# A change to a kernel

A Trainium2 kernel in Tile for eight cores. Each change is traced through the code before it is run; then its result is given, and at the end why.

## The inputs

From the reference program:

~~~python
kernel_name = 'mk_decoder_postln_d1_seqx_r8_7f679b'
~~~

The reference program's inputs, by name, type and shape, before any split over the cores:

~~~text
x: bfloat16 [16, 64, 256]
ctx_2048: bfloat16 [16, 64, 256]
L0_attn_Wq: bfloat16 [256, 256]
L0_attn_Wk: bfloat16 [256, 256]
L0_attn_Wv: bfloat16 [256, 256]
L0_attn_Wo: bfloat16 [256, 256]
L0_xattn_Wq: bfloat16 [64, 64]
L0_xattn_bq: bfloat16 [64]
L0_xattn_Wk: bfloat16 [64, 64]
L0_xattn_bk: bfloat16 [64]
L0_xattn_Wv: bfloat16 [64, 64]
L0_xattn_bv: bfloat16 [64]
L0_xattn_Wo: bfloat16 [64, 64]
L0_xattn_bo: bfloat16 [64]
L0_ffn_rms_weight: bfloat16 [256]
L0_ffn_router_w: bfloat16 [256, 8]
L0_ffn_w_gate: bfloat16 [8, 256, 128]
L0_ffn_w_up: bfloat16 [8, 256, 128]
L0_ffn_w_down: bfloat16 [8, 128, 256]
L0_ffn_sw_gate: bfloat16 [256, 128]
L0_ffn_sw_up: bfloat16 [256, 128]
L0_ffn_sw_down: bfloat16 [128, 256]
~~~

## The kernel

This version passes the check below.

~~~python
import numpy as np
import ml_dtypes
from concourse import mybir
from concourse.libnrt import ArmIdentity
from concourse.replica_groups import get_cc_xor_peer_info
BF = mybir.dt.bfloat16
F32 = mybir.dt.float32
ALU = mybir.AluOpType
ACTF = mybir.ActivationFunctionType
ALL = ("core_a", "core_b", "hbm")
def input_shard_spec():
    return {
        "x": (ALL, None, None),
        "ctx_2048": (ALL, None, None),
    }
def _tables():
    p = np.arange(128)
    rot = np.zeros((128, 128), np.float32)
    for o in range(128):
        g, c = o // 8, o % 8
        if c < 4:
            rot[o, g * 8 + c + 4] = -1.0
        else:
            rot[o, g * 8 + c - 4] = 1.0
    par = ((p[:, None] // 16) % 2 == np.arange(2)[None, :]).astype(np.float32)
    m16 = (p[:, None] // 8 == np.arange(16)[None, :]).astype(np.float32)
    half = (p[:, None] // 64 == np.arange(2)[None, :]).astype(np.float32)
    masks = np.concatenate([par, half, m16], axis=1).astype(np.float32)
    c1 = np.concatenate([np.eye(128, dtype=np.float32), rot.T], axis=1).astype(ml_dtypes.bfloat16)
    inv = 1.0 / 10000.0 ** (np.arange(0, 8, 2, dtype=np.float32) / np.float32(8))
    f = np.arange(256, dtype=np.float32)[None, :] * inv[p % 4].astype(np.float32)[:, None]
    cs = np.stack([np.cos(f).reshape(128, 2, 128), np.sin(f).reshape(128, 2, 128)], axis=2)
    return masks, c1, cs.reshape(128, 512).astype(ml_dtypes.bfloat16)
def kernel(tc, ins, outs):
    nc = tc.nc
    out = outs[0]
    V, S, G, T, SP = nc.vector, nc.scalar, nc.gpsimd, nc.tensor, nc.sync
    tm, t1, t2 = _tables()
    mdram = nc.inline_tensor(tm, name="masktab")
    c1dram = nc.inline_tensor(t1, name="rottab")
    csdram = nc.inline_tensor(t2, name="cstab")
    with (
        tc.sbuf_pool(name="w", bufs=1) as wp,
        tc.sbuf_pool(name="pt", bufs=3) as ptp,
        tc.psum_pool(name="pa", bufs=2) as pa,
        tc.psum_pool(name="pz", bufs=1) as pz,
        tc.psum_pool(name="pb", bufs=3) as pb,
    ):
        tiles = {}
        def sb(shape, dt, name):
            if name not in tiles:
                tiles[name] = wp.tile(shape, dt, name=name)
            return tiles[name]
        def ps(shape, dt=F32):
            return pb.tile(shape, dt, name="ps")
        xb = sb([128, 256], BF, "xb")
        wq = sb([128, 2, 256], BF, "wq")
        wk = sb([128, 2, 256], BF, "wk")
        wv = sb([128, 2, 256], BF, "wv")
        wo = sb([128, 2, 256], BF, "wo")
        masks = sb([128, 20], F32, "masks")
        c1 = sb([128, 256], BF, "c1")
        cs = sb([128, 512], BF, "cs")
        ctx = sb([128, 256], BF, "ctx")
        wdup = sb([128, 4, 64], BF, "wdup")
        rows = sb([4, 128], BF, "rows")
        brow = sb([1, 2, 2, 128], BF, "brow")
        rwb = sb([128, 2, 8], BF, "rwb")
        wg = sb([128, 2, 9, 128], BF, "wg")
        wu = sb([128, 2, 9, 128], BF, "wu")
        wd = sb([128, 9, 256], BF, "wd")
        ident = sb([128, 128], BF, "ident")
        warm = sb([128, 512], BF, "warm")
        vaug = sb([128, 16, 17], BF, "vaug")
        vxa = sb([128, 2, 16, 9], BF, "vxa")
        ident32 = sb([128, 128], F32, "ident32")
        rw32 = sb([128, 2, 8], F32, "rw32")
        eps5 = sb([128, 1], F32, "eps5")
        ones1 = sb([128, 1], BF, "ones1")
        rec_all = sb([128, 48], F32, "rec_all")
        nhalf = sb([128, 2], F32, "nhalf")
        rT = c1[:, 128:256]
        par, half, m16 = masks[:, 0:2], masks[:, 2:4], masks[:, 4:20]
        def wsrc(k):
            return ins["L0_attn_W" + k][:, :].rearrange("(a p) i -> p a i", p=128)
        mine = sb([128, 256], BF, "mine")
        with tc.manual_schedule():
            V.memset(warm[:], 0.0)
            SP.dma_start(out=wq[:], in_=wsrc("q"))
            S.dma_start(out=xb[:], in_=ins["x"][:, :, :].rearrange("b s d -> (b s) d"))
            SP.dma_start(out=wk[:], in_=wsrc("k"))
            S.preload_act_table_set("natural_log_exp_and_others")
            SP.dma_start(out=wv[:], in_=wsrc("v"))
            SP.dma_start(out=masks[:], in_=mdram[:, :])
            def wdup_dma(j, k):
                SP.dma_start(
                    out=wdup[:, j, :], in_=ins["L0_xattn_W" + k][:, :].unsqueeze(0).to_broadcast([2, 64, 64])
                )
            wdup_dma(0, "k")
            SP.dma_start(out=c1[:], in_=c1dram[:, :])
            SP.dma_start(out=ctx[:], in_=ins["ctx_2048"][:, :, :].rearrange("b s d -> (b s) d"))
            SP.dma_start(out=wo[:], in_=wsrc("o"))
            SP.dma_start(out=cs[:], in_=csdram[:, :])
            wdup_dma(2, "q")
            wdup_dma(1, "v")
            wdup_dma(3, "o")
            G.memset(ident[:], 1.0)
            G.affine_select(
                out=ident[:],
                in_=ident[:],
                compare_op=ALU.is_equal,
                fill=0.0,
                base=0,
                pattern=[[-1, 128]],
                channel_multiplier=1,
            )
            for dst, k in (
                (brow[0:1, 0, 0, :], "k"),
                (brow[0:1, 1, 0, :], "q"),
                (rows[0:1, :], "v"),
                (rows[1:2, :], "o"),
            ):
                G.dma_start(
                    out=dst.rearrange("p (b o) -> p b o", b=2),
                    in_=ins["L0_xattn_b" + k][:].unsqueeze(0).unsqueeze(0).to_broadcast([1, 2, 64]),
                )
            G.dma_start(out=rows[2:4, :], in_=ins["L0_ffn_rms_weight"][:].rearrange("(k d) -> k d", k=2))
            wbd = sb([128, 4, 128], BF, "wbd")
            def blockdiag(w0, w1):
                for b in range(2):
                    G.tensor_scalar(
                        out=wbd[:, w0:w1, b * 64 : b * 64 + 64],
                        in0=wdup[:, w0:w1, :],
                        scalar1=half[:, b : b + 1],
                        scalar2=1.0,
                        op0=ALU.mult,
                        op1=ALU.mult,
                    )
            G.memset(ones1[:], 1.0)
            blockdiag(0, 1)
            brv = brow[:].rearrange("p j r (g a c) -> p j r g a c", a=2, c=4)
            for a, sign in ((0, -1.0), (1, 1.0)):
                G.tensor_scalar(
                    out=brv[:, :, 1, :, a, :],
                    in0=brv[:, :, 0, :, 1 - a, :],
                    scalar1=sign,
                    scalar2=1.0,
                    op0=ALU.mult,
                    op1=ALU.mult,
                )
            G.memset(eps5[:], 1e-5)
            G.memset(vxa[:, :, :, 8:9], 1.0)
            G.memset(nhalf[:], -0.5)
            blockdiag(1, 4)
            SP.dma_start(out=rwb[:], in_=ins["L0_ffn_router_w"][:, :].rearrange("(k p) e -> p k e", p=128))
            for t, k in ((wg, "gate"), (wu, "up")):
                if k == "up":
                    SP.dma_start(out=wd[:, 0:8, :], in_=ins["L0_ffn_w_down"][:, :, :].rearrange("e p f -> p e f"))
                    SP.dma_start(out=wd[:, 8, :], in_=ins["L0_ffn_sw_down"][:, :])
                for dk in range(2):
                    SP.dma_start(
                        out=t[:, dk, 0:8, :],
                        in_=ins["L0_ffn_w_" + k][:, dk * 128 : (dk + 1) * 128, :].rearrange("e p f -> p e f"),
                    )
                SP.dma_start(
                    out=t[:, :, 8, :], in_=ins["L0_ffn_sw_" + k][:, :].rearrange("(k p) f -> p k f", p=128)
                )
            wrm = pa.tile([128, 2, 512], F32, name="st")
            for i, n in enumerate((512, 512, 512, 512, 128)):
                T.matmul(wrm[:, i % 2, 0:n], lhsT=warm[:, 0:128], rhs=warm[:, 0:n], start=True, stop=True)
            V.memset(vaug[:, :, 16:17], 1.0)
            xT = sb([128, 2, 128], BF, "xT")
            def wtrans(w, outs):
                for ik in range(2):
                    for a in range(2):
                        T.transpose(
                            outs[ik][:, a * 128 : (a + 1) * 128], w[:, a, ik * 128 : (ik + 1) * 128], ident[:]
                        )
            def proj(wt, i, p):
                for ik in range(2):
                    T.matmul(
                        p,
                        lhsT=wt[ik][:, i * 128 : (i + 1) * 128],
                        rhs=xT[:, ik, :],
                        start=ik == 0,
                        stop=ik == 1,
                    )
            wqT = sb([128, 2, 256], BF, "wqT")
            wkT = [sb([128, 256], BF, f"wkT{ik}") for ik in range(2)]
            wvT = sb([128, 2, 256], BF, "wvT")
            woT = sb([128, 2, 256], BF, "woT")
            qm = sb([128, 2, 2, 128], BF, "qm")
            kT = sb([128, 2, 128], BF, "kT")
            p = ps([128, 2, 256], BF)
            wtrans(wq, [p[:, 0], p[:, 1]])
            V.tensor_copy(
                out=wqT[:].rearrange("p k (i a c) -> p k i a c", i=2, a=2),
                in_=p[:].rearrange("p k (a i c) -> p k i a c", a=2, i=2),
            )
            p = ps([128, 2, 128], BF)
            for ik in range(2):
                T.transpose(p[:, ik, :], xb[:, ik * 128 : (ik + 1) * 128], ident[:])
            S.copy(out=xT[:], in_=p[:])
            pk = [ps([128, 256], BF), pa.tile([128, 256], BF, name="st")]
            wtrans(wk, pk)
            for ik, copy in ((0, V.tensor_copy), (1, S.copy)):
                copy(
                    out=wkT[ik][:].rearrange("p (i a c) -> p i a c", i=2, a=2),
                    in_=pk[ik][:].rearrange("p (a i c) -> p i a c", a=2, i=2),
                )
            q0, q1 = ps([128, 128]), ps([128, 128])
            wqTs = [wqT[:, 0], wqT[:, 1]]
            proj(wqTs, 0, q0[:])
            proj(wqTs, 1, q1[:])
            p2 = ps([128, 2, 128])
            for i in range(2):
                proj(wkT, i, p2[:, i, :])
            for pr in range(2):
                V.tensor_scalar(
                    out=qm[:, pr, 0, :], in0=q0[:], scalar1=par[:, pr : pr + 1], scalar2=None, op0=ALU.mult
                )
                S.mul(out=qm[:, pr, 1, :], in_=q1[:], mul=par[:, pr : pr + 1])
            pwv = pz.tile([128, 2, 256], BF, name="z")
            wtrans(wv, [pwv[:, 0], pwv[:, 1]])
            S.copy(out=kT[:], in_=p2[:])
            V.tensor_copy(out=wvT[:], in_=pwv[:])
            wxk = sb([128, 2, 128], BF, "wxk")
            wx2 = sb([128, 4, 128], BF, "wx2")
            cols = sb([128, 4], F32, "cols")
            colsb = sb([128, 4], BF, "colsb")
            wxp = ps([128, 256])
            T.matmul(wxp[:], lhsT=wbd[:, 0, :], rhs=c1[:], start=True, stop=True)
            kr = ps([128, 2, 256])
            def krope_bias(r):
                T.matmul(
                    kr[:, r, :],
                    lhsT=brow[0:1, 0, r, :],
                    rhs=ones1[0:1, :].to_broadcast([1, 256]),
                    start=r == 0,
                    stop=False,
                )
            krope_bias(0)
            S.copy(out=wxk[:].rearrange("p r o -> p (r o)"), in_=wxp[:])
            pts = sb([128, 2, 2, 4, 64], BF, "pts")
            sts = []
            for a in range(2):
                st = pa.tile([128, 2, 512], F32, name="st")
                for i in range(2):
                    for b in range(2):
                        for jj in range(2):
                            r = 32 * (2 * a + jj)
                            T.matmul(
                                st[b * 64 : b * 64 + 64, jj, i * 128 : i * 128 + 128],
                                lhsT=kT[r : r + 32, i, b * 64 : b * 64 + 64],
                                rhs=qm[r : r + 32, :, i, b * 64 : b * 64 + 64],
                                start=True,
                                stop=True,
                            )
                sts.append(st)
            for a, sl in ((0, slice(0, 2)), (1, slice(0, 1)), (1, slice(1, 2))):
                S.activation(
                    out=pts[:, a, sl, :, :].rearrange("p j h q -> p j (h q)"),
                    in_=sts[a][:, sl, 0:256],
                    func=ACTF.Exp,
                    scale=0.25,
                )
            p = ps([128, 256])
            for ik in range(2):
                T.matmul(p[:], lhsT=xT[:, ik, :], rhs=wvT[:, ik, :], start=ik == 0, stop=ik == 1)
            for a in range(2):
                sl = slice(8 * a, 8 * a + 8)
                V.tensor_copy(out=vaug[:, sl, 0:16], in_=p[:].rearrange("p (h d) -> p h d", h=16)[:, sl, :])
            krope_bias(1)
            wop = pz.tile([128, 2, 256], BF, name="z")
            wtrans(wo, [wop[:, 0], wop[:, 1]])
            V.tensor_copy(out=woT[:], in_=wop[:])
            pc = ps([128, 4])
            T.matmul(pc[:], lhsT=rows[:], rhs=ident[0:4, 0:4], start=True, stop=True)
            S.copy(out=colsb[:], in_=pc[:])
            S.copy(out=cols[:], in_=pc[:])
            S.preload_act_table_set("abs_reciprocal_sqrt_and_small")
            kr2 = sb([128, 2, 256], F32, "kr2")
            kx = sb([128, 256], BF, "kx")
            kmask = sb([128, 16, 256], BF, "kmask")
            R = {}
            def z1_init():
                R["z1"] = pz.tile([128, 256], F32, name="z")
                T.matmul(R["z1"][:], lhsT=ident[:], rhs=xb[:], start=True, stop=False)
            rec_s = rec_all[:, 0:16]
            on = sb([128, 16, 16], BF, "on")
            oT = sb([128, 2, 128], BF, "oT")
            def self_av():
                R["o"] = o = pa.tile([128, 16, 17], F32, name="st")
                for a in range(2):
                    for h in (0, 1, 4, 5, 2, 3, 6, 7):
                        for b in range(2):
                            sl = slice(b * 64, b * 64 + 64)
                            T.matmul(
                                o[sl, 8 * a + h, :],
                                lhsT=pts[sl, a, (h // 2) % 2, (h // 4) * 2 + h % 2, :],
                                rhs=vaug[sl, 8 * a + h, :],
                                start=True,
                                stop=True,
                            )
                V.reciprocal(out=rec_s, in_=o[:, :, 16])
            def self_norm(a):
                sl = slice(8 * a, 8 * a + 8)
                V.tensor_tensor(
                    out=on[:, sl, :],
                    in0=R["o"][:, sl, 0:16],
                    in1=rec_s[:, sl].unsqueeze(2).to_broadcast([128, 8, 16]),
                    op=ALU.mult,
                )
            def self_trans():
                R["pt"] = [pa.tile([128, 128], BF, name="st") for _ in range(2)]
                for a in range(2):
                    T.transpose(
                        R["pt"][a][:], on[:, 8 * a : 8 * a + 8, :].rearrange("p h d -> p (h d)"), ident[:]
                    )
            def self_out():
                S.copy(out=oT[:, 0, :], in_=R["pt"][0][:])
                S.copy(out=oT[:, 1, :], in_=R["pt"][1][:])
                for a in range(2):
                    T.matmul(R["z1"][:], lhsT=oT[:, a, :], rhs=woT[:, a, :], start=False, stop=a == 1)
            self_av()
            z1_init()
            for r in range(2):
                T.matmul(kr[:, r, :], lhsT=wxk[:, r, :], rhs=ctx[:], start=False, stop=r == 1)
            for _ in range(3):
                T.matmul(R["z1"][:], lhsT=warm[:, 0:128], rhs=warm[:, 0:256], start=False, stop=False)
            self_norm(0)
            self_norm(1)
            V.tensor_tensor(
                out=kr2[:].rearrange("p r (a t) -> p a r t", a=2),
                in0=kr[:].rearrange("p r (a t) -> p a r t", a=2),
                in1=cs[:].rearrange("p (a r t) -> p a r t", a=2, r=2),
                op=ALU.mult,
            )
            self_trans()
            wxp = pa.tile([128, 2, 512], F32, name="st")
            T.matmul(wxp[:, 0, 0:256], lhsT=wbd[:, 2, :], rhs=c1[:], start=True, stop=True)
            for a, w in enumerate((1, 3)):
                T.matmul(wxp[:, 0, 256 + a * 128 : 384 + a * 128], lhsT=wbd[:, w, :], rhs=ident[:], start=True, stop=True)
            self_out()
            S.copy(out=wx2[:].rearrange("p w o -> p (w o)"), in_=wxp[:, 0, :])
            G.tensor_tensor(out=kx[:], in0=kr2[:, 0, :], in1=kr2[:, 1, :], op=ALU.add)
            for j in range(6):
                G.tensor_scalar(
                    out=kmask[:, j, :],
                    in0=kx[:],
                    scalar1=m16[:, j : j + 1],
                    scalar2=1.0,
                    op0=ALU.mult,
                    op1=ALU.mult,
                )
            def kmask_v(j):
                V.tensor_scalar(
                    out=kmask[:, j, :], in0=kx[:], scalar1=m16[:, j : j + 1], scalar2=None, op0=ALU.mult
                )
            def ln_stats(zs, name):
                st = sb([128, len(zs), 6], F32, name + "_st")
                for i, z in enumerate(zs):
                    V.bn_stats(out=st[:, i, :], in_=z)
                mv = sb([128, 2], F32, name + "_mv")
                V.bn_aggr(out=mv[:], in_=st[:])
                return mv
            def rstd(mv, scale, bias, name):
                r = sb([128, 1], F32, name + "_rs")
                S.activation(
                    out=r[:], in_=mv[:, 1:2], func=ACTF.Abs_reciprocal_sqrt, bias=bias[:], scale=scale
                )
                return r
            def center(dst, z, mv):
                V.tensor_scalar(out=dst, in0=z, scalar1=mv[:, 0:1], scalar2=None, op0=ALU.subtract)
            def norm(dst, z, mv, r):
                V.tensor_scalar(
                    out=dst, in0=z, scalar1=mv[:, 0:1], scalar2=r[:], op0=ALU.subtract, op1=ALU.mult
                )
            def scaled(dst, zc, r):
                V.tensor_scalar(out=dst, in0=zc, scalar1=r[:], scalar2=None, op0=ALU.mult)
            x1h = sb([128, 256], BF, "x1h")
            zc1 = sb([128, 256], F32, "zc1")
            def ln1_stats():
                mv = ln_stats([R["z1"][:]], "ln1")
                r = rstd(mv, 1.0, eps5, "ln1")
                center(zc1[:, 128:256], R["z1"][:, 128:256], mv)
                norm(x1h[:, 0:128], R["z1"][:, 0:128], mv, r)
                R["mv1"] = mv
                return r
            r1 = ln1_stats()
            S.preload_act_table_set("natural_log_exp_and_others")
            def q_bias():
                R["q"] = []
                for _ in range(2):
                    qr = ps([128, 1, 2, 128])
                    for r in range(2):
                        T.matmul(
                            qr[:, 0, r, :],
                            lhsT=brow[0:1, 1, r, :],
                            rhs=ones1[0:1, :].to_broadcast([1, 128]),
                            start=r == 0,
                            stop=False,
                        )
                    R["q"].append(qr)
            q_bias()
            vp = pa.tile([128, 2, 128], F32, name="st")
            for st in range(2):
                T.matmul(vp[:, st, :], lhsT=ctx[:, st * 128 : st * 128 + 128], rhs=wx2[:, 2, :], start=True, stop=True)
            S.copy(out=vxa[:, :, :, 0:8], in_=vp[:].rearrange("p s (j c) -> p s j c", c=8))
            wrm2 = pa.tile([128, 512], F32, name="st")
            def spin2(n):
                for i in range(n):
                    T.matmul(wrm2[:], lhsT=warm[:, 0:128], rhs=warm[:], start=True, stop=True)
            spin2(3)
            x1l = sb([128, 256], BF, "x1l")
            qr2 = sb([128, 2, 2, 128], F32, "qr2")
            qx = sb([128, 256], BF, "qx")
            def tsl(tt):
                return slice(tt * 128, tt * 128 + 128)
            def qrope_mm(tt):
                for r in range(2):
                    T.matmul(R["q"][tt][:, 0, r, :], lhsT=wx2[:, r, :], rhs=x1h[:, tsl(tt)], start=False, stop=r == 1)
            def qrope_dve(tt):
                V.tensor_tensor(
                    out=qr2[:, tt, :, :].rearrange("p r t -> p (r t)"),
                    in0=R["q"][tt][:, 0, :, :].rearrange("p r t -> p (r t)"),
                    in1=cs[:, tt * 256 : tt * 256 + 256],
                    op=ALU.mult,
                )
                V.tensor_tensor(out=qx[:, tsl(tt)], in0=qr2[:, tt, 0, :], in1=qr2[:, tt, 1, :], op=ALU.add)
            def x1_low():
                center(zc1[:, 0:128], R["z1"][:, 0:128], R["mv1"])
                V.scalar_tensor_tensor(
                    out=x1l[:], in0=zc1[:], scalar=r1[:], in1=x1h[:], op0=ALU.mult, op1=ALU.subtract
                )
            qrope_mm(0)
            spin2(1)
            scaled(x1h[:, tsl(1)], zc1[:, tsl(1)], r1)
            qrope_dve(0)
            qrope_mm(1)
            spin2(2)
            qrope_dve(1)
            for j in range(6, 16):
                kmask_v(j)
            x1_low()
            wds = sb([128, 9], F32, "wds")
            wdm = sb([128, 9], F32, "wdm")
            wdc = sb([128, 9, 256], BF, "wdc")
            for sl in (slice(0, 4), slice(4, 9)):
                V.tensor_reduce(out=wds[:, sl], in_=wd[:, sl, :], op=ALU.add, axis=mybir.AxisListType.X)
                G.tensor_scalar(
                    out=wdm[:, sl], in0=wds[:, sl], scalar1=-1.0 / 256, scalar2=1.0, op0=ALU.mult, op1=ALU.mult
                )
            def wd_center(eng, e):
                eng.tensor_scalar(
                    out=wdc[:, e, :], in0=wd[:, e, :], scalar1=1.0, scalar2=wdm[:, e : e + 1], op0=ALU.mult, op1=ALU.add
                )
            for e in range(3, 9):
                wd_center(G, e)
            pxs, oxs = {}, {}
            def x_scores(n):
                tt, jg = n // 4, n % 4
                step = 2 if n in (0, 7) else 4
                sxs = {}
                for jj in range(4):
                    if jj == 0 or n == 0 and jj == 2:
                        shape = [128, 2 if n == 0 else 4, 2, 128]
                        sx = ps(shape) if n == 0 and jj == 0 else pa.tile(shape, F32, name="st")
                        base = jj
                    if jj % step == 0:
                        sxs[jj] = sx[:, jj - base : jj - base + step]
                    for st in range(2):
                        T.matmul(
                            sx[:, jj - base, st, :],
                            lhsT=kmask[:, jg * 4 + jj, st * 128 : st * 128 + 128],
                            rhs=qx[:, tsl(tt)],
                            start=True,
                            stop=True,
                        )
                px = ptp.tile([128, 4, 2, 128], BF, name="px")
                for j0 in range(0, 4, step):
                    S.activation(
                        out=px[:, j0 : j0 + step], in_=sxs[j0], func=ACTF.Exp, scale=float(1.0 / np.sqrt(8.0))
                    )
                pxs[n] = px
            def x_av(n):
                tt, jg = n // 4, n % 4
                if jg == 0 or n == 7:
                    R["ox"] = ps([128, 16 if tt == 0 else (4 if n == 7 else 12), 9])
                    R["ox0"] = 4 * jg
                o0 = jg * 4 - R["ox0"]
                oxs[tt, jg // 3 if tt == 1 else 0] = R["ox"]
                for jj in range(4):
                    for st in range(2):
                        T.matmul(
                            R["ox"][:, o0 + jj, :],
                            lhsT=pxs[n][:, jj, st, :],
                            rhs=vxa[:, st, jg * 4 + jj, :],
                            start=st == 0,
                            stop=st == 1,
                        )
            rec_x = rec_all[:, 16:48].rearrange("p (a j) -> p a j", a=2)
            onx = sb([128, 2, 128], BF, "onx")
            oTx = sb([128, 2, 128], BF, "oTx")
            st2 = sb([128, 2, 6], F32, "ln2_st")
            def x_norm(tt, part=0):
                j0, nj = (0, 16) if tt == 0 else ((0, 12), (12, 4))[part]
                ox, rec = oxs[tt, part], rec_x[:, tt, j0 : j0 + nj]
                V.reciprocal(out=rec, in_=ox[:, :, 8])
                V.tensor_tensor(
                    out=onx[:, tt, j0 * 8 : (j0 + nj) * 8].rearrange("p (j c) -> p j c", c=8),
                    in0=ox[:, :, 0:8],
                    in1=rec.unsqueeze(2).to_broadcast([128, nj, 8]),
                    op=ALU.mult,
                )
            def spin_z2(tt, n):
                for _ in range(n):
                    T.matmul(R["z2", tt][:], lhsT=warm[:, 0:128], rhs=warm[:, 0:128], start=False, stop=False)
            def x_trans(tt):
                pt = ps([128, 128], BF)
                T.transpose(pt[:], onx[:, tt, :], ident[:])
                V.tensor_copy(out=oTx[:, tt, :], in_=pt[:])
            def x_out(tt):
                T.matmul(R["z2", tt][:], lhsT=wx2[:, 3, :], rhs=oTx[:, tt, :], start=False, stop=True)
                V.bn_stats(out=st2[:, tt, :], in_=R["z2", tt][:])
            x_scores(0)
            x_scores(1)
            x_scores(2)
            def z2_init(tt, parts=(0, 1)):
                if 0 in parts:
                    z = pz.tile([128, 128], F32, name="z") if tt == 0 else ps([128, 128])
                    R["z2", tt] = z
                    T.matmul(z[:], lhsT=ident[:], rhs=x1h[:, tsl(tt)], start=True, stop=False)
                    T.matmul(
                        z[:], lhsT=wx2[:, 3, :], rhs=colsb[:, 0:1].to_broadcast([128, 128]), start=False, stop=False
                    )
                if 1 in parts:
                    z = R["z2", tt]
                    T.matmul(
                        z[:], lhsT=ident[:], rhs=colsb[:, 1:2].to_broadcast([128, 128]), start=False, stop=False
                    )
                    T.matmul(z[:], lhsT=ident[:], rhs=x1l[:, tsl(tt)], start=False, stop=False)
            x_av(0)
            x_scores(3)
            x_av(1)
            z2_init(0, (0,))
            x_scores(4)
            x_av(2)
            z2_init(0, (1,))
            x_scores(5)
            x_av(3)
            x_norm(0)
            V.tensor_copy(out=ident32[:], in_=ident[:])
            V.tensor_copy(out=rw32[:], in_=rwb[:])
            for e in range(3):
                wd_center(V, e)
            x_scores(6)
            x_av(4)
            x_scores(7)
            S.preload_act_table_set("silu_and_others")
            x_trans(0)
            z2_init(1)
            spin_z2(0, 2)
            x_out(0)
            x_av(5)
            x_av(6)
            x_norm(1, 0)
            spin_z2(1, 5)
            x_av(7)
            wrm3 = pa.tile([128, 2, 512], F32, name="st")
            def spin3(n):
                for i in range(n):
                    T.matmul(wrm3[:, i % 2, :], lhsT=warm[:, 0:128], rhs=warm[:], start=True, stop=True)
            spin3(2)
            x_norm(1, 1)
            cl = sb([128, 48], F32, "cl")
            bad = sb([128, 48], BF, "bad")
            flag = sb([1, 1], mybir.dt.int32, "flag")
            G.tensor_scalar(out=cl[:], in0=rec_all[:], scalar1=1e-30, scalar2=1e30, op0=ALU.max, op1=ALU.min)
            x_trans(1)
            spin3(1)
            x_out(1)
            V.tensor_tensor(out=bad[:], in0=cl[:], in1=rec_all[:], op=ALU.not_equal)
            spin3(1)
            pf = pa.tile([1, 48], F32, name="st")
            T.matmul(pf[:], lhsT=ones1[:], rhs=bad[:], start=True, stop=True)
            spin3(1)
            def tail(fast):
                mv2 = sb([128, 2], F32, "ln2_mv")
                V.bn_aggr(out=mv2[:], in_=st2[:])
                zc2 = sb([128, 256], F32, "zc2")
                x2b = sb([128, 256], BF, "x2b")
                hT = sb([128, 2, 128], BF, "hT")
                hT32 = sb([128, 2, 128], F32, "hT32")
                vv = sb([128, 2], F32, "vv")
                rr = sb([128, 2], F32, "rr")
                rh, r2 = rr[:, 0:1], rr[:, 1:2]
                rh5 = sb([128, 2], F32, "rh5")
                hp = []
                for k in range(2):
                    center(zc2[:, tsl(k)], R["z2", k][:], mv2)
                    p = ps([128, 128])
                    T.transpose(p[:], zc2[:, tsl(k)], ident32[:])
                    hp.append(p)
                G.tensor_scalar(
                    out=vv[:, 0:1], in0=mv2[:, 1:2], scalar1=1.0 + 1e-6, scalar2=1e-11, op0=ALU.mult, op1=ALU.add
                )
                G.tensor_scalar(out=vv[:, 1:2], in0=mv2[:, 1:2], scalar1=1e-5, scalar2=1.0, op0=ALU.add, op1=ALU.mult)
                G.tensor_tensor(out=rr[:], in0=vv[:], in1=nhalf[:], op=ALU.pow)
                for i, c in enumerate((0.5, -0.5)):
                    G.tensor_scalar(out=rh5[:, i : i + 1], in0=rh, scalar1=c, scalar2=1.0, op0=ALU.mult, op1=ALU.mult)
                for k in range(2):
                    V.tensor_scalar(out=hT[:, k, :], in0=hp[k][:], scalar1=cols[:, 2 + k : 3 + k], scalar2=None, op0=ALU.mult)
                    S.mul(out=hT32[:, k, :], in_=hp[k][:], mul=cols[:, 2 + k : 3 + k])
                if fast:
                    V.tensor_reduce(out=flag[:], in_=pf[:], op=ALU.max, axis=mybir.AxisListType.X)
                G.tensor_scalar(out=x2b[:], in0=zc2[:], scalar1=r2, scalar2=1.0, op0=ALU.mult, op1=ALU.mult)
                def expert_mm(bank, slots):
                    for k in range(2):
                        for n, (o, w, e, ne) in enumerate(slots):
                            T.matmul(
                                bank[:, o : o + ne, :],
                                lhsT=hT[:, k, :],
                                rhs=w[:, k, e : e + ne, :],
                                start=k == 0 and n == 0,
                                stop=k == 1 and n == len(slots) - 1,
                            )
                def silu(g, ne, src):
                    sg = sb([128, ne, 128], BF, f"sg{g}")
                    S.activation(out=sg[:], in_=src[:], func=ACTF.Silu, scale=rh)
                    return sg
                au = sb([128, 9, 128], BF, "au")
                aw = sb([128, 9, 128], BF, "aw")
                m8 = sb([128, 8], F32, "m8")
                nb = sb([128, 1], F32, "nb")
                m05 = sb([128, 8], F32, "m05")
                th = sb([128, 8], F32, "th")
                lgs = sb([128, 8], F32, "lgs")
                wr = sb([128, 8], F32, "wr")
                wdiag = sb([128, 9, 128], BF, "wdiag")
                gt0 = pa.tile([128, 4, 128], F32, name="st")
                expert_mm(gt0, [(0, wg, 0, 4)])
                lg = ps([128, 8])
                for k in range(2):
                    T.matmul(lg[:], lhsT=hT32[:, k, :], rhs=rw32[:, k, :], start=k == 0, stop=k == 1)
                gu2 = ps([128, 2, 128])
                expert_mm(gu2, [(0, wg, 8, 1), (1, wu, 8, 1)])
                sg0 = silu(0, 4, gt0)
                sg2 = silu(2, 1, gu2[:, 0:1, :])
                V.max(out=m8[:], in_=lg[:])
                V.tensor_copy(out=lgs[:], in_=lg[:])
                V.tensor_scalar(out=nb[:], in0=m8[:, 0:1], scalar1=m8[:, 1:2], scalar2=rh5[:, 1:2], op0=ALU.add, op1=ALU.mult)
                V.tensor_scalar(out=m05[:], in0=lgs[:], scalar1=m8[:, 1:2], scalar2=rh5[:, 0:1], op0=ALU.is_ge, op1=ALU.mult)
                S.activation(out=th[:], in_=lgs[:], func=ACTF.Tanh, scale=rh, bias=nb[:])
                V.tensor_tensor(out=au[:, 8:9, :], in0=sg2[:], in1=gu2[:, 1:2, :], op=ALU.mult)
                V.scalar_tensor_tensor(out=wr[:], in0=th[:], scalar=1.0, in1=m05[:], op0=ALU.add, op1=ALU.mult)
                for e in (8, *range(3, 8)):
                    G.tensor_scalar(
                        out=wdiag[:, e, :],
                        in0=ident[:],
                        scalar1=wr[:, e : e + 1] if e < 8 else rh,
                        scalar2=1.0,
                        op0=ALU.mult,
                        op1=ALU.mult,
                    )
                up0 = ps([128, 4, 128])
                expert_mm(up0, [(0, wu, 0, 4)])
                gt1 = pa.tile([128, 4, 128], F32, name="st")
                expert_mm(gt1, [(0, wg, 4, 4)])
                sg1 = silu(1, 4, gt1)
                up1 = pa.tile([128, 4, 128], F32, name="st")
                expert_mm(up1, [(0, wu, 4, 4)])
                z3 = pz.tile([128, 256], F32, name="z")
                T.matmul(z3[:], lhsT=ident[:], rhs=x2b[:], start=True, stop=False)
                def glu(e0, ne):
                    g, up, sg = (0, up0, sg0) if e0 < 4 else (1, up1, sg1)
                    sl = slice(e0 - 4 * g, e0 - 4 * g + ne)
                    V.tensor_tensor(out=au[:, e0 : e0 + ne, :], in0=sg[:, sl, :], in1=up[:, sl, :], op=ALU.mult)
                def trans(e0, ne):
                    at = ps([128, ne, 128])
                    for i in range(ne):
                        e = e0 + i
                        T.matmul(
                            at[:, i, :],
                            lhsT=au[:, e, :],
                            rhs=wdiag[:, e, :],
                            start=True,
                            stop=True,
                        )
                    return at
                def evac(copy, at, e0, ne):
                    copy(out=aw[:, e0 : e0 + ne, :], in_=at[:])
                def down(e0, ne):
                    for e in range(e0, e0 + ne):
                        T.matmul(z3[:], lhsT=aw[:, e, :], rhs=wdc[:, e, :], start=False, stop=e == 7)
                at8 = trans(8, 1)
                glu(0, 4)
                for e in range(3):
                    V.tensor_scalar(
                        out=wdiag[:, e, :], in0=ident[:], scalar1=wr[:, e : e + 1], scalar2=None, op0=ALU.mult
                    )
                evac(S.copy, at8, 8, 1)
                glu(4, 2)
                at0 = trans(0, 2)
                at2 = trans(2, 2)
                evac(S.copy, at0, 0, 2)
                evac(S.copy, at2, 2, 2)
                S.preload_act_table_set("abs_reciprocal_sqrt_and_small")
                glu(6, 2)
                down(8, 1)
                at4 = trans(4, 2)
                evac(V.tensor_copy, at4, 4, 2)
                down(0, 1)
                at6 = trans(6, 2)
                evac(V.tensor_copy, at6, 6, 2)
                down(1, 1)
                down(2, 2)
                down(4, 2)
                down(6, 2)
                if fast:
                    R["bad"] = nc.values_load(
                        flag[0:1, 0:1],
                        engines=[
                            mybir.EngineType.PE,
                            mybir.EngineType.DVE,
                            mybir.EngineType.Activation,
                            mybir.EngineType.Pool,
                        ],
                        min_val=0,
                        max_val=128,
                    )
                sq = sb([128, 256], F32, "sq")
                ss = sb([128, 1], F32, "ss")
                r3 = sb([128, 1], F32, "r3")
                zc3 = sb([128, 128], F32, "zc3")
                S.activation(out=sq[:], in_=z3[:], func=ACTF.Square, accum_out=ss[:])
                V.tensor_copy(out=zc3[:], in_=z3[:, tsl(1)])
                S.activation(
                    out=r3[:], in_=ss[:], func=ACTF.Abs_reciprocal_sqrt, bias=eps5[:], scale=1.0 / 256
                )
                V.tensor_scalar(out=mine[:, tsl(0)], in0=z3[:, tsl(0)], scalar1=r3[:], scalar2=None, op0=ALU.mult)
                S.mul(out=mine[:, tsl(1)], in_=zc3[:], mul=r3[:])
            tail(True)
        with tc.If(R["bad"] != 0):
            sp = sb([128, 8, 2, 64], BF, "sp")
            sd = sb([128, 8, 64], F32, "sd")
            smx = sb([128, 8], F32, "smx")
            V.memset(sp[:], 0.0)
            for a in range(2):
                s0 = pa.tile([128, 2, 512], F32, name="st")
                for jj in range(2):
                    r = 32 * (2 * a + jj)
                    for i in range(2):
                        for pr in range(2):
                            for b in range(2):
                                T.matmul(
                                    s0[b * 64 : b * 64 + 64, jj, (i * 2 + pr) * 64 : (i * 2 + pr + 1) * 64],
                                    lhsT=qm[r : r + 32, pr, i, b * 64 : b * 64 + 64],
                                    rhs=kT[r : r + 32, i, b * 64 : b * 64 + 64],
                                    start=True,
                                    stop=True,
                                )
                for jj in range(2):
                    s0v = s0[:, jj, 0:256].rearrange("p (h k) -> p h k", k=64)
                    sl = slice(jj * 4, jj * 4 + 4)
                    V.tensor_reduce(out=smx[:, sl], in_=s0v, op=ALU.max, axis=mybir.AxisListType.X)
                    V.tensor_tensor(
                        out=sd[:, sl, :],
                        in0=s0v,
                        in1=smx[:, sl].unsqueeze(2).to_broadcast([128, 4, 64]),
                        op=ALU.subtract,
                    )
                for b in range(2):
                    S.activation(
                        out=sp[b * 64 : b * 64 + 64, :, b, :], in_=sd[b * 64 : b * 64 + 64], func=ACTF.Exp, scale=0.25
                    )
                for jj in range(2):
                    tp = ps([128, 4, 128], BF)
                    for h in range(4):
                        T.transpose(tp[:, h, :], sp[:, jj * 4 + h, :, :].rearrange("p b k -> p (b k)"), ident[:])
                    for b in range(2):
                        V.tensor_copy(
                            out=pts[b * 64 : b * 64 + 64, a, jj, :, :],
                            in_=tp[b * 64 : b * 64 + 64, :, b * 64 : b * 64 + 64],
                        )
            z1_init()
            self_av()
            self_norm(0)
            self_norm(1)
            self_trans()
            self_out()
            r1 = ln1_stats()
            q_bias()
            scaled(x1h[:, tsl(1)], zc1[:, tsl(1)], r1)
            x1_low()
            for tt in range(2):
                qrope_mm(tt)
                qrope_dve(tt)
            xd = sb([128, 4, 256], F32, "xd")
            xe = sb([128, 4, 256], BF, "xe")
            xmx = sb([128, 4], F32, "xmx")
            for tt in range(2):
                z2_init(tt)
                for n in range(4 * tt, 4 * tt + 4):
                    sx = pa.tile([128, 4, 256], F32, name="st")
                    for jj in range(4):
                        T.matmul(
                            sx[:, jj, :], lhsT=qx[:, tsl(tt)], rhs=kmask[:, (n % 4) * 4 + jj, :], start=True, stop=True
                        )
                    V.tensor_reduce(out=xmx[:], in_=sx[:], op=ALU.max, axis=mybir.AxisListType.X)
                    V.tensor_tensor(
                        out=xd[:], in0=sx[:], in1=xmx[:].unsqueeze(2).to_broadcast([128, 4, 256]), op=ALU.subtract
                    )
                    S.activation(out=xe[:], in_=xd[:], func=ACTF.Exp, scale=float(1.0 / np.sqrt(8.0)))
                    px = ptp.tile([128, 4, 2, 128], BF, name="px")
                    tp = pa.tile([128, 4, 2, 128], BF, name="st")
                    for jj in range(4):
                        for st in range(2):
                            T.transpose(tp[:, jj, st, :], xe[:, jj, st * 128 : st * 128 + 128], ident[:])
                    V.tensor_copy(out=px[:], in_=tp[:])
                    pxs[n] = px
                    x_av(n)
                for part in range(1 + tt):
                    x_norm(tt, part)
                x_trans(tt)
                x_out(tt)
            tail(False)
        every = sb([128, 8, 256], BF, "every")
        ov = out[:, :, :].rearrange("b s d -> (b s) d").rearrange("(r p) f -> p r f", p=128)
        routes = {}
        for k in range(512):
            arm = ArmIdentity(k, n=512)
            routes[k] = get_cc_xor_peer_info(arm.logical, arm.logical % 8, node_id_4=arm.node_id_4)
        arrivals = {}
        for k in range(512):
            arm = ArmIdentity(k, n=512)
            home, rank = (arm.node_id_4, arm.logical // 8), arm.logical % 8
            if rank:
                arrivals[home, rank] = routes[k].peer_dma_mask.bit_count()
        pieces = (slice(1, 3), slice(4, 6), slice(3, 7, 3), slice(7, 8))
        ranks = [range(8)[sl] for sl in pieces]
        with tc.collective(replica_groups=[list(range(8))], shared_outs=[every[:]], sems=len(pieces)) as cc:
            for arm in tc.SwitchCoreId([mybir.EngineType.Pool, mybir.EngineType.SP], n=512):
                home, rank = (arm.node_id_4, arm.logical // 8), arm.logical % 8
                if rank:
                    to = routes[int(arm)]
                    (g,) = [g for g, rs in enumerate(ranks) if rank in rs]
                    cc.remote_dma(
                        every[:, rank, :],
                        mine[:],
                        remote_sem=cc.sems[g],
                        pid=to.peer_pid,
                        routing_id=to.peer_routing_id,
                        dma_engine_mask=to.peer_dma_mask,
                    )
                else:
                    cc.wait_entry_barrier(synchronizes=[every[:, 1:8, :]])
                    SP.dma_start(out=ov[:, 0, :], in_=mine[:])
                    for g, sl in enumerate(pieces):
                        cc.wait_inc(cc.sems[g], sum(arrivals[home, r] for r in ranks[g]), acquire=[every[:, sl, :]])
                    for sl in pieces:
                        SP.dma_start(out=ov[:, sl, :], in_=every[:, sl, :])
~~~

## The check

Each version is built for the chip and then run in the instruction-level simulator with its race detector on. The run must end, and the outputs must be finite and agree with the reference within bounds. A version can fail by a data race, a semaphore race, a deadlock, NaN or inf, wrong values, a read of memory that it has not written, or a refusal by the build. The simulator fills memory that was never written with NaN and refuses most reads of bytes that still belong to an earlier tile. Tile gives a tile its slot at its first write; tiles of one tag take their slots in the order in which the code first writes them, while other ready work may be reordered; a deadlock over slots is found when the kernel is built.

## Change 1, to the kernel above

~~~diff
--- before.py
+++ after.py
@@ -73,8 +73,6 @@
         warm = sb([128, 512], BF, "warm")
         vaug = sb([128, 16, 17], BF, "vaug")
         vxa = sb([128, 2, 16, 9], BF, "vxa")
-        ident32 = sb([128, 128], F32, "ident32")
-        rw32 = sb([128, 2, 8], F32, "rw32")
         eps5 = sb([128, 1], F32, "eps5")
         ones1 = sb([128, 1], BF, "ones1")
         rec_all = sb([128, 48], F32, "rec_all")
@@ -443,6 +441,19 @@
             for j in range(6, 16):
                 kmask_v(j)
             x1_low()
+            rwf = sb([128, 2, 8], F32, "rwf")
+            rwh = sb([128, 2, 8], BF, "rwh")
+            rwl = sb([128, 2, 8], BF, "rwl")
+            def w_fold(eng, dst, src, k, dims):
+                eng.tensor_scalar(
+                    out=dst[:, k].rearrange(dims), in0=src[:, k].rearrange(dims), scalar1=cols[:, 2 + k : 3 + k], scalar2=1.0, op0=ALU.mult, op1=ALU.mult
+                )
+            for k in range(2):
+                w_fold(G, wg, wg, k, "p e f -> p (e f)")
+            for k in range(2):
+                w_fold(G, rwf, rwb, k, "p e -> p e")
+            G.tensor_copy(out=rwh[:], in_=rwf[:])
+            G.tensor_tensor(out=rwl[:], in0=rwf[:], in1=rwh[:], op=ALU.subtract)
             wds = sb([128, 9], F32, "wds")
             wdm = sb([128, 9], F32, "wdm")
             wdc = sb([128, 9, 256], BF, "wdc")
@@ -550,21 +561,21 @@
             x_scores(5)
             x_av(3)
             x_norm(0)
-            V.tensor_copy(out=ident32[:], in_=ident[:])
-            V.tensor_copy(out=rw32[:], in_=rwb[:])
-            for e in range(3):
-                wd_center(V, e)
+            for k in range(2):
+                w_fold(V, wu, wu, k, "p e f -> p (e f)")
             x_scores(6)
             x_av(4)
             x_scores(7)
             S.preload_act_table_set("silu_and_others")
             x_trans(0)
+            for e in range(2):
+                wd_center(V, e)
             z2_init(1)
             spin_z2(0, 2)
-            x_out(0)
             x_av(5)
             x_av(6)
             x_norm(1, 0)
+            x_out(0)
             spin_z2(1, 5)
             x_av(7)
             wrm3 = pa.tile([128, 2, 512], F32, name="st")
@@ -577,6 +588,7 @@
             bad = sb([128, 48], BF, "bad")
             flag = sb([1, 1], mybir.dt.int32, "flag")
             G.tensor_scalar(out=cl[:], in0=rec_all[:], scalar1=1e-30, scalar2=1e30, op0=ALU.max, op1=ALU.min)
+            wd_center(G, 2)
             x_trans(1)
             spin3(1)
             x_out(1)
@@ -588,20 +600,28 @@
             def tail(fast):
                 mv2 = sb([128, 2], F32, "ln2_mv")
                 V.bn_aggr(out=mv2[:], in_=st2[:])
+                zh = sb([128, 256], BF, "zh")
+                zl = sb([128, 256], BF, "zl")
                 zc2 = sb([128, 256], F32, "zc2")
                 x2b = sb([128, 256], BF, "x2b")
                 hT = sb([128, 2, 128], BF, "hT")
-                hT32 = sb([128, 2, 128], F32, "hT32")
+                hTl = sb([128, 2, 128], BF, "hTl")
                 vv = sb([128, 2], F32, "vv")
                 rr = sb([128, 2], F32, "rr")
                 rh, r2 = rr[:, 0:1], rr[:, 1:2]
                 rh5 = sb([128, 2], F32, "rh5")
                 hp = []
                 for k in range(2):
-                    center(zc2[:, tsl(k)], R["z2", k][:], mv2)
-                    p = ps([128, 128])
-                    T.transpose(p[:], zc2[:, tsl(k)], ident32[:])
+                    center(zh[:, tsl(k)], R["z2", k][:], mv2)
+                    p = ps([128, 128], BF)
+                    T.transpose(p[:], zh[:, tsl(k)], ident[:])
                     hp.append(p)
+                for k in range(2):
+                    S.copy(out=hT[:, k, :], in_=hp[k][:])
+                    V.scalar_tensor_tensor(
+                        out=zl[:, tsl(k)], in0=R["z2", k][:], scalar=mv2[:, 0:1], in1=zh[:, tsl(k)], op0=ALU.subtract, op1=ALU.subtract
+                    )
+                hp = None
                 G.tensor_scalar(
                     out=vv[:, 0:1], in0=mv2[:, 1:2], scalar1=1.0 + 1e-6, scalar2=1e-11, op0=ALU.mult, op1=ALU.add
                 )
@@ -609,14 +629,10 @@
                 G.tensor_tensor(out=rr[:], in0=vv[:], in1=nhalf[:], op=ALU.pow)
                 for i, c in enumerate((0.5, -0.5)):
                     G.tensor_scalar(out=rh5[:, i : i + 1], in0=rh, scalar1=c, scalar2=1.0, op0=ALU.mult, op1=ALU.mult)
-                for k in range(2):
-                    V.tensor_scalar(out=hT[:, k, :], in0=hp[k][:], scalar1=cols[:, 2 + k : 3 + k], scalar2=None, op0=ALU.mult)
-                    S.mul(out=hT32[:, k, :], in_=hp[k][:], mul=cols[:, 2 + k : 3 + k])
                 if fast:
                     V.tensor_reduce(out=flag[:], in_=pf[:], op=ALU.max, axis=mybir.AxisListType.X)
-                G.tensor_scalar(out=x2b[:], in0=zc2[:], scalar1=r2, scalar2=1.0, op0=ALU.mult, op1=ALU.mult)
-                def expert_mm(bank, slots):
-                    for k in range(2):
+                def expert_mm(bank, slots, ks=(0, 1)):
+                    for k in ks:
                         for n, (o, w, e, ne) in enumerate(slots):
                             T.matmul(
                                 bank[:, o : o + ne, :],
@@ -639,12 +655,18 @@
                 wr = sb([128, 8], F32, "wr")
                 wdiag = sb([128, 9, 128], BF, "wdiag")
                 gt0 = pa.tile([128, 4, 128], F32, name="st")
-                expert_mm(gt0, [(0, wg, 0, 4)])
-                lg = ps([128, 8])
+                expert_mm(gt0, [(0, wg, 0, 4)], (0,))
+                lp = ps([128, 2, 128], BF)
                 for k in range(2):
-                    T.matmul(lg[:], lhsT=hT32[:, k, :], rhs=rw32[:, k, :], start=k == 0, stop=k == 1)
+                    T.transpose(lp[:, k, :], zl[:, tsl(k)], ident[:])
+                V.tensor_copy(out=hTl[:], in_=lp[:])
+                expert_mm(gt0, [(0, wg, 0, 4)], (1,))
                 gu2 = ps([128, 2, 128])
                 expert_mm(gu2, [(0, wg, 8, 1), (1, wu, 8, 1)])
+                lg = ps([128, 8])
+                terms = [(x, y, k) for x, y in ((hT, rwh), (hT, rwl), (hTl, rwh)) for k in range(2)]
+                for n, (x, y, k) in enumerate(terms):
+                    T.matmul(lg[:], lhsT=x[:, k, :], rhs=y[:, k, :], start=n == 0, stop=n == 5)
                 sg0 = silu(0, 4, gt0)
                 sg2 = silu(2, 1, gu2[:, 0:1, :])
                 V.max(out=m8[:], in_=lg[:])
@@ -652,10 +674,8 @@
                 V.tensor_scalar(out=nb[:], in0=m8[:, 0:1], scalar1=m8[:, 1:2], scalar2=rh5[:, 1:2], op0=ALU.add, op1=ALU.mult)
                 V.tensor_scalar(out=m05[:], in0=lgs[:], scalar1=m8[:, 1:2], scalar2=rh5[:, 0:1], op0=ALU.is_ge, op1=ALU.mult)
                 S.activation(out=th[:], in_=lgs[:], func=ACTF.Tanh, scale=rh, bias=nb[:])
-                V.tensor_tensor(out=au[:, 8:9, :], in0=sg2[:], in1=gu2[:, 1:2, :], op=ALU.mult)
-                V.scalar_tensor_tensor(out=wr[:], in0=th[:], scalar=1.0, in1=m05[:], op0=ALU.add, op1=ALU.mult)
-                for e in (8, *range(3, 8)):
-                    G.tensor_scalar(
+                def w_diag(eng, e):
+                    eng.tensor_scalar(
                         out=wdiag[:, e, :],
                         in0=ident[:],
                         scalar1=wr[:, e : e + 1] if e < 8 else rh,
@@ -663,6 +683,9 @@
                         op0=ALU.mult,
                         op1=ALU.mult,
                     )
+                w_diag(G, 8)
+                G.tensor_tensor(out=zc2[:], in0=zh[:], in1=zl[:], op=ALU.add)
+                G.tensor_scalar(out=x2b[:], in0=zc2[:], scalar1=r2, scalar2=1.0, op0=ALU.mult, op1=ALU.mult)
                 up0 = ps([128, 4, 128])
                 expert_mm(up0, [(0, wu, 0, 4)])
                 gt1 = pa.tile([128, 4, 128], F32, name="st")
@@ -693,28 +716,31 @@
                 def down(e0, ne):
                     for e in range(e0, e0 + ne):
                         T.matmul(z3[:], lhsT=aw[:, e, :], rhs=wdc[:, e, :], start=False, stop=e == 7)
-                at8 = trans(8, 1)
-                glu(0, 4)
+                glu(0, 2)
+                V.scalar_tensor_tensor(out=wr[:], in0=th[:], scalar=1.0, in1=m05[:], op0=ALU.add, op1=ALU.mult)
+                for e in range(3, 8):
+                    w_diag(G, e)
+                glu(2, 2)
                 for e in range(3):
-                    V.tensor_scalar(
-                        out=wdiag[:, e, :], in0=ident[:], scalar1=wr[:, e : e + 1], scalar2=None, op0=ALU.mult
-                    )
-                evac(S.copy, at8, 8, 1)
+                    w_diag(V, e)
+                at0 = trans(0, 2)
+                evac(S.copy, at0, 0, 2)
+                V.tensor_tensor(out=au[:, 8:9, :], in0=sg2[:], in1=gu2[:, 1:2, :], op=ALU.mult)
                 glu(4, 2)
-                at0 = trans(0, 2)
                 at2 = trans(2, 2)
-                evac(S.copy, at0, 0, 2)
                 evac(S.copy, at2, 2, 2)
                 S.preload_act_table_set("abs_reciprocal_sqrt_and_small")
+                at8 = trans(8, 1)
+                evac(V.tensor_copy, at8, 8, 1)
                 glu(6, 2)
-                down(8, 1)
+                down(0, 2)
                 at4 = trans(4, 2)
                 evac(V.tensor_copy, at4, 4, 2)
-                down(0, 1)
+                down(2, 1)
+                down(8, 1)
                 at6 = trans(6, 2)
                 evac(V.tensor_copy, at6, 6, 2)
-                down(1, 1)
-                down(2, 2)
+                down(3, 1)
                 down(4, 2)
                 down(6, 2)
                 if fast:
~~~

### Trace

1. Hunks in order.
 - Setup: `ident32` and `rw32` go.
 - After `x1_low()`: new SBUF tiles `rwf`, `rwh`, `rwl`; `w_fold` scales `wg` in place on G, writes `rwf` from `rwb`, then splits it.
 - After `x_norm(0)`: `w_fold(V, wu, wu, ...)` replaces the two copies and three `wd_center(V, e)`.
 - After `x_trans(0)`: `wd_center(V, e)` for 0 and 1; `x_out(0)` moves behind `x_norm(1, 0)`.
 - After `cl`: `wd_center(G, 2)`.
 - `tail` start: `zh`, `zl`, `hTl`; bf16 transposes; `hT` copied by S; `hT32` goes.
 - `expert_mm` takes `ks`; `gt0` is split around `lp` (tag `ps`); `lg` sums six terms and follows `gu2`.
 - `x2b` moves behind `w_diag(G, 8)`, and `zc2` becomes `zh + zl`.
 - End of tail: `glu`, `trans`, `evac` and `down` are reordered, and the `gu2` read for `au[:, 8:9]` comes later.

2. Do removed names survive? `ident32` was read by the tail transpose, which now uses `ident[:]`. `rw32` and `hT32` fed only the `lg` matmul, now fed by `hT`, `hTl`, `rwh`, `rwl`. The fallback branch uses `ident` and calls the same `tail`. No stale name remains.

3. Is each new operand written first? `cols` is written by `S.copy(out=cols[:], in_=pc[:])` well before. `wg`, `wu` and `rwb` come by DMA issued before. `rwh` and `rwl` have G writers ahead of `lg`. `zh` comes from `center`, `zl` from the V subtraction, `hTl` from `V.tensor_copy(out=hTl[:], in_=lp[:])`. All 256 columns of `zh` and `zl` are covered by `tsl(0)` and `tsl(1)`.

4. Is the fold numerically the same thing? `rows[2:4]` holds the RMS weight as (k d), so `cols[p, 2+k]` is weight k*128+p. `wg[p, k, ...]` holds input row k*128+p, for both the routed and shared slots. `dst[:, k]` is [128, 9, 128], flattened to 1152. The old code multiplied `hT` by that column; now the product sits on the weights and `hT` is plain centred data. One bf16 rounding moves from activations to weights, of the same order as before.
 Could it be folded twice? `w_fold` runs outside `tail`, so `tail(False)` meets weights folded once.

5. Router precision. `rwf` is fp32, `rwh` its bf16 rounding, `rwl` the remainder rounded; `zl` is (z − mean) − `zh`. `terms` gives hT·rwh, hT·rwl, hTl·rwh for k = 0, 1: six matmuls, start at n = 0, stop at n = 5. The missing low·low term is about 2^-18 relative, and the remainders' rounding is similar. That suffices unless the second and third logits nearly tie, and earlier bf16 stages cost more.

6. Legality. `zl` takes one PSUM input (`R["z2", k]`) and one SBUF input, so the two-PSUM limit on VectorE that the Trainium skill states is kept. Every added G operation reads and writes SBUF only. `T.transpose(p[:], zh..., ident[:])` is bf16 in and bf16 out; `lp` is two unit-step transposes of 128 elements, so each pair fills an aligned word. In-place `w_fold(V, ...)` uses identical input and output patterns, so the two ports touch matching halves; the skill's partial-overlap hazard needs a shift, and the shift here is 0. `zh` plus `zl` start on partition 0. The mixed-dtype `rwl` subtraction on G is elementwise; the Trainium skill does not say anything against it.

7. Accumulation groups. `expert_mm(gt0, ..., (0,))` has start true, stop false; the later `(1,)` has start false, stop true. Between them PE writes only `lp`, another tile in another bank, so `gt0`'s bits stay set. `gt0` is 4×128 fp32, one bank. For `z2` of tt 0, the moved `x_out(0)` has only `x_av` matmuls and `z2_init(1)` between, in other tiles.

8. `z3`: start with `x2b`; then down covers 0,1 / 2 / 8 / 3 / 4,5 / 6,7: all nine, with `stop=e == 7` on the last. Each evac precedes its down: `at0` before `down(0, 2)`, `at2` before `down(2, 1)`, `at8` before `down(8, 1)`, `at4` before `down(4, 2)`, `at6` before `down(6, 2)`. `wdc` 0 and 1 are on V, 2 on G, 3 to 8 on G: complete.

9. Slots of `ps` (3), around the moved `x_out(0)`. `x_av(4)` takes C, `x_trans(0)` D, `z2_init(1)` E, `x_av(7)` F. At F, D was copied out and C read by `x_norm(1, 0)`, both earlier. The second `pt` comes after `x_norm(1, 1)`. At tail entry only E is held, so the two `hp` tiles take the other slots.
 Does the new late read of E block them? No third tile is wanted until `lp`, and by then `zl` for k = 1 and both `S.copy(out=hT...)` stand earlier.

10. Slots deeper in the tail. `lp`, `gu2`, `lg` fill three. `up0` needs one: `lp` is freed by the `hTl` copy, and `lg` by `V.max` and the `lgs` copy. `gu2` now stays held until `au[:, 8:9]`. At `at0`: `gu2`, `up0` and one free slot. At `at2`: `up0` was consumed by `glu(2, 2)` and `gu2` by the `au` product, both ahead in the code. `at8`, `at4`, `at6` then follow evacuations of earlier ones. The suspicion that holding `gu2` starves `trans` ends here: at most three are live.

11. `pa` and `pz`. `gt0` follows the last `spin3(1)`, and `pf` is read by the `flag` reduce before `gt0`; `gt1` takes the other slot, `up1` follows `sg0`. `z3` takes the only `z` slot after z2 of tt 0; its new last reader, `zl` for k = 0, is earlier.

12. Engine cycles, by queue order. PE waits for `zl` (V) at `lp`, then for `hTl` (V) at `lg`; V waits for `lp` only before that copy. S runs hT copies, `sg0`, `sg2`, `th`, `sg1`; `th` needs `nb` and `lgs` from V, which need `lg` only. PE's `up1` needs `sg0`, which precedes `th`. G's `w_diag` 8, `zc2`, `x2b` need V's earlier work; PE's `z3` needs `x2b`. V's `wr` follows `glu(0, 2)`, needing `up0` and `sg0`; G's `w_diag` 3 to 7 then wait on `wr`. PE's `at0` needs `au` 0,1 and V's `wdiag` 0,1; V's later `glu(4, 2)` needs `up1`, issued before `at0`. V's `evac(V.tensor_copy, at8, ...)` needs `au` 8 and `wdiag` 8. Every wait points backward.

13. ScalarE tables. `S.copy` needs no new function; Silu and Tanh precede the later preload, as `sg1` stands before `glu`. `evac(S.copy, at2, 2, 2)` stands before it as well.

14. Space: removed 512 + 64 + 1024 bytes per partition, added 64 + 32 + 32 + 3×512 = 1664. Growth is 64 bytes.

15. Weighing. No certain fault appears. The riskiest new access is the late `gu2` read for `au[:, 8:9]`, closed by its place before `at2 = trans(2, 2)`; next is the extra bf16 rounding of the folded weights, which replaces an equal one. The forecast is a pass, with residual doubt on value bounds.

Verdict before the run: it passes the check (chance of passing: 85 in 100).

### Result

The version passed the check.

## Why change 1 passed

A near version read memory that it had not written, or went out of bounds:

~~~text
concourse.bass_interp.WorkerFailure: Worker process crashed during simulation: 1 (exit code 1), 2 (exit code 1), 3 (exit code 1), 4 (exit code 1), 5 (exit code 1), 6 (exit code 1), 7 (exit code 1), 8 (exit code 1)
Worker 1 raised RuntimeError: Attempt to read data for sbuf tensor wr_671 (id: 95) accessed memory that's uninitialized
(The other workers' errors are in this exception's `raised`, and on stderr.)
~~~

From that version to this one:

~~~diff
--- before.py
+++ after.py
@@ -687,6 +687,4 @@
                 G.tensor_tensor(out=zc2[:], in0=zh[:], in1=zl[:], op=ALU.add)
                 G.tensor_scalar(out=x2b[:], in0=zc2[:], scalar1=r2, scalar2=1.0, op0=ALU.mult, op1=ALU.mult)
-                for e in range(3, 8):
-                    w_diag(G, e)
                 up0 = ps([128, 4, 128])
                 expert_mm(up0, [(0, wu, 0, 4)])
@@ -721,4 +719,6 @@
                 glu(0, 2)
                 V.scalar_tensor_tensor(out=wr[:], in0=th[:], scalar=1.0, in1=m05[:], op0=ALU.add, op1=ALU.mult)
+                for e in range(3, 8):
+                    w_diag(G, e)
                 glu(2, 2)
                 for e in range(3):
~~~

The change moves the write of `wr` from before the diagonal build to after `glu(0, 2)`. `w_diag` reads `wr[:, e : e + 1]` for e below 8, so every such call must stand after `V.scalar_tensor_tensor(out=wr[:], ...)`. In this version both `for e in range(3, 8): w_diag(G, e)` and the V loop over `range(3)` do. `w_diag(G, 8)` may stay early, because it takes `rh` instead.

The near version kept the G loop right after `x2b`, ahead of the only writer of `wr`. Different engines do not rescue that: Tile tracks dependencies through access history, and at that point the history holds no write of `wr` for G to wait on. Its run stopped with "sbuf tensor wr_671" read while "uninitialized". The message names the tensor but not the reader; likely it is the first call, `w_diag(G, 3)`. The differing lines only move that loop below the write.

In the earlier passing kernel the same reads were protected because the `wr` write directly preceded `for e in (8, *range(3, 8))`. The deciding rule, that a read waits only for a writer issued before it, comes from the code's order and the message. The near version on a chip: not run.

The trace in hindsight. The forecast was right. Step 12 decided it: `w_diag` 3 to 7 wait on `wr`, which stands earlier. Step 3 left `wr` out.

Step 4, "One bf16 rounding moves from activations to weights": `zh` still rounds the activations to bf16, so the rounding of `wg` and `wu` is added. Step 15, "replaces an equal one", is false likewise.

Step 7, "only `x_av` matmuls and `z2_init(1)` between": `z2_init(1)` precedes the old place too; `x_out(0)` passes only `x_av(5)`, `x_av(6)` and `x_norm(1, 0)`.

Step 10, "At `at0`: `gu2`, `up0` and one free slot": `glu(2, 2)` has read `up0` before `at0`, leaving only `gu2` live.

Step 12, "which need `lg` only": `nb` also takes `rh5[:, 1:2]`, which G writes earlier in `tail`.

The result settles the doubt on value bounds, for the check's inputs in the simulator.

To carry over. When a change delays the write of a small tile that helpers on several engines read, list every call that reads it and check that each stands after the write in code order. A call left ahead of its only writer has nothing to wait for.
